# A change to a kernel

A Trainium2 kernel in raw Bass. Each change is traced through the code before it is run; then its result is given, and at the end why.

## The inputs

From the reference program:

~~~python
kernel_name = 'mk_decoder_preln_d1_seqx_r4_fb8ff1'
~~~

The reference program's inputs, by name, type and shape:

~~~text
x: float32 [64, 128, 256]
ctx_1024: float32 [64, 128, 256]
mask_BxSxS2_ik1: int32 [64, 128, 128]
L0_attn_w_q: float32 [256, 256]
L0_attn_w_k: float32 [256, 64]
L0_attn_w_v: float32 [256, 64]
L0_attn_w_o: float32 [256, 256]
L0_attn_g: float32 [256]
L0_xattn_Wq: float32 [1024, 256]
L0_xattn_bq: float32 [1024]
L0_xattn_Wk: float32 [1024, 256]
L0_xattn_bk: float32 [1024]
L0_xattn_Wv: float32 [1024, 256]
L0_xattn_bv: float32 [1024]
L0_xattn_Wo: float32 [256, 1024]
L0_xattn_bo: float32 [256]
L0_ffn_weight: float32 [256, 256]
L0_ffn_bias: float32 [256]
~~~

## The kernel

This version passes the check below. Parts that the changes do not touch are left out, as marked.

~~~python
from contextlib import ExitStack
import numpy as np
import concourse.bass as bass
from concourse import mybir
F32 = mybir.dt.float32
F32R = mybir.dt.float32r
BF16 = mybir.dt.bfloat16
I32 = mybir.dt.int32
ALU = mybir.AluOpType
ACT = mybir.ActivationFunctionType
AX_X = mybir.AxisListType.X
P = 128
B, S, D = 64, 128, 256
KC = D // P
PAIR = 2
UNITS = B // PAIR
HEADS, KV, DH = 16, 4, 16
DX = 1024
XC = DX // P
GROUPS = 4
W = PAIR * D
# ... lines 22 to 33 left out
MAGIC = 1.5 * 2.0 ** 20
# ... lines 35 to 46 stand in the diff
    def back(self, k):
        return Step(self.n - k, self.mod - k)
    def live(self):
        return not isinstance(self.n, int) or 0 <= self.n < UNITS
def at_least(eng, sem, n):
    if not isinstance(n, int) or n > 0:
        eng.wait_ge(sem, n)
# ... lines 54 to 65 left out
def decoder_layer(nc, x_d, ctx_d, mask_d, wq_d, wk_d, wv_d, wo_d, g_d, Wq_d, bq_d, Wk_d, bk_d,
                  Wv_d, bv_d, Wo_d, bo_d, fw_d, fb_d, const_d, out_d):
    with ExitStack() as stack:
        def sb(name, shape, dt=F32):
            return stack.enter_context(nc.sbuf_tensor(name, [P] + shape, dt))
        def sem(name):
            return stack.enter_context(nc.semaphore(name))
        const = sb("const", [C_END])
        ident = const[:, C_ID:C_ID + P]
        rope_q = const[:, C_RQ:C_RQ + P]
        rope_k = const[:, C_RK:C_RK + 2 * P].rearrange("p (v n) -> p v n", v=2)
        ident_bf = sb("ident_bf", [P], BF16)
# ... lines 78 to 88 stand in the diff
        u_0 = sb("u_0", [1])
# ... lines 90 to 96 stand in the diff
        x = sb("x", [4, PAIR, D])
# ... lines 98 to 100 left out
        stats = sb("stats", [3, PAIR, 6])
# ... lines 102 to 111 stand in the diff
        kS = sb("kS", [2, 2, 2, PAIR, P], F32R)
        V = sb("V", [2, PAIR, KV, 2 * DH])
        top = sb("top", [PAIR, GROUPS, 2, 2])
        topN = sb("topN", [PAIR, 2, P], BF16)
        topT = sb("topT", [PAIR, 2, P], BF16)
# ... lines 117 to 124 stand in the diff
        e_bias = sb("e_bias", [2, PAIR])
        a = sb("a", [2, PAIR, P])
# ... lines 127 to 133 stand in the diff
        inv_scale = sb("inv_scale", [PAIR * NB])
# ... lines 135 to 143 stand in the diff
        Wk = place_a[:, XC * D:].rearrange("p (j n) -> p j n", **chunks)
        Wv = place_b[:, 0:XC * D].rearrange("p (j n) -> p j n", **chunks)
        Wo = place_b[:, XC * D:].rearrange("p (j n) -> p j n", j=KC)
# ... lines 147 to 153 stand in the diff
        x1, x1b, xn2, xn3 = (place_c[:, k * 2 * W:(k + 1) * 2 * W]
                             .rearrange("p (r b n) -> p r b n", r=2, b=PAIR) for k in range(4))
# ... lines 156 to 162 stand in the diff
        y_out = [sem(f"y_out{r}") for r in range(2)]
        stacked = [sem(f"stacked{r}") for r in range(2)]
        attn_in, Wo_in, score_in, value_in, rest_in = (
# ... lines 166 to 171 stand in the diff
        rstd_done = [sem(f"rstd_done{i}") for i in range(3)]
        xn_done = [sem(f"xn_done{i}") for i in range(3)]
        v_done = sem("v_done")
        high_done = [sem("q_high_done"), sem("k_high_done")]
        low_done = [sem("q_low_done"), sem("k_low_done")]
        s1_done = [sem(f"s1_done{b}") for b in range(PAIR)]
        max_done = [sem(f"max_done{b}") for b in range(PAIR)]
        hi_done = [sem(f"hi_done{b}") for b in range(PAIR)]
        top_done = [sem(f"top_done{b}") for b in range(PAIR)]
        s2_done = [sem(f"s2_done{b}") for b in range(PAIR)]
# ... lines 182 to 188 stand in the diff
        quant = sem("quant")
        quo_done, rnd_done = sem("quo_done"), sem("rnd_done")
        xd_done = sem("xd_done")
        set_pool, set_dve = sem("set_pool"), sem("set_dve")
        set_pe, set_act = sem("set_pe"), sem("set_act")
# ... lines 194 to 197 left out
        block = stack.enter_context(nc.Block())
# ... lines 199 to 205 stand in the diff
                return w.rearrange("(c p) n -> p c n", c=c)
            def row_everywhere(v):
                return v.rearrange("(a n) -> a n", a=1).broadcast_to([P, D])
            def load_x(t):
                at_least(sp, out["wo"], t.n - 3)
                sp.dma_start(x[:, t.mod, :, :], x_u[t.n]).then_inc(x_in[t.mod], 16)
            load_x(Step(0, 0))
            sp.dma_start(const[:], const_d).then_inc(attn_in, 16)
# ... lines 214 to 221 stand in the diff
                sp.dma_start(b_cols[:, n, :], b_d.rearrange("(p j) -> p j", j=XC)).then_inc(score_in, 16)
            for w, w_d, arrived in ((Wq, Wq_d, score_in), (Wk, Wk_d, score_in), (Wv, Wv_d, value_in)):
                sp.dma_start(w[:], w_d.rearrange("(p j) n -> p j n", j=XC)).then_inc(arrived, 16)
            sp.dma_start(y_bias[:], row_everywhere(bo_d)).then_inc(rest_in, 16)
            sp.dma_start(f_bias[:], row_everywhere(fb_d)).then_inc(rest_in, 16)
            sp.dma_start(fw[:], rows(fw_d, KC)).then_inc(rest_in, 16)
            sp.dma_start(wo[:], rows(wo_d, KC)).then_inc(rest_in, 16)
# ... lines 229 to 268 left out
        def _(pe):
            mm, tr = nc.tensor.matmul, nc.tensor.transpose
            def score_side():
# ... lines 272 to 278 left out
                pe.wait_ge(set_act, 1)
                for c in range(KC):
                    for j in range(XC):
# ... lines 282 to 288 stand in the diff
                              start=(j == 0), stop=(j == XC - 1))
                for j in range(XC):
                    last = mm(ps_s[:, 1, D:D + 1], b_wide[:, 0, j, :], b_cols[:, 0, j:j + 1],
                              start=(j == 0), stop=(j == XC - 1))
                for c in range(KC):
                    for j in range(XC):
                        last = mm(ps_s[:, 1, D + 1 + c:D + 2 + c], Wk[:, j, c * P:(c + 1) * P],
# ... lines 296 to 305 stand in the diff
                                  WoT[:, j, :], start=(j == 0), stop=(j == XC - 1))
                last.then_inc(set_pe, 1)
                for j in range(XC):
                    last = mm(ps_f[:, 3, 0:D], b_wide[:, 1, j, :], WoT[:, j, :],
# ... lines 310 to 334 stand in the diff
                v = t.back(lag)
                if not v.live():
                    return
                at_least(pe, ready, count(v))
                bank_free(t, name)
                for c in range(KC):
                    for b in range(PAIR):
                        k = c * PAIR + b
                        last = tr(bank(name)[:, k * P:(k + 1) * P], src(v, b, c), ident)
                last.then_inc(done[name], 1)
            def products(t, lag, name, lhsT, w, waits):
                v = t.back(lag)
                if not v.live():
                    return
                for sm in waits:
                    at_least(pe, sm, v.n + 1)
                bank_free(t, name)
                for b in range(PAIR):
                    for c in range(KC):
# ... lines 354 to 359 stand in the diff
                    return
                r = v.mod % 2
                if b == 0:
                    pe.wait_ge(stacked[r], STACK * (v.n - r) + 2 * STACK)
# ... lines 364 to 373 left out
            def transpose_max(t, b):
                v = t.back(2)
                if not v.live():
                    return
                name = f"mT{b}"
                pe.wait_ge(top_done[b], v.n + 1)
                bank_free(t, name)
                to = bank(name)[:, 0:P].bitcast(BF16)
                for ch in range(2):
                    last = tr(to[:, ch * P:(ch + 1) * P], topN[:, b, ch, :], ident_bf[:])
                last.then_inc(done[name], 1)
            def scores(t, b):
# ... lines 386 to 390 left out
                for g in range(GROUPS):
                    for h in range(2):
                        to = ps_s[:, g, h * 256:(h + 1) * 256]
# ... lines 394 to 396 left out
            def weighted_values(t, b):
                v = t.back(2)
                if not v.live():
                    return
# ... lines 401 to 407 stand in the diff
                    last = mm(bank(name)[32 * kv:32 * kv + 32, :], V[:, v.mod % 2, b, kv, :], pr,
                              start=True, stop=True)
                last.then_inc(done[name], 1)
            def transpose_out(t, b):
# ... lines 412 to 417 left out
                for k in range(4):
                    last = tr(bank(name)[:, k * P:(k + 1) * P], O[:, b, k * P:(k + 1) * P], ident)
                last.then_inc(done[name], 1)
            def step(t):
# ... lines 422 to 457 stand in the diff
                    pe.wait_ge(out["ot0"], t.n - 2)
                transposes(t, 3, "snT", lambda v, b, c: s[:, b, c * P:(c + 1) * P],
                           out["ot1"], lambda v: v.n + 1)
                v = t.back(4)
                if v.live():
                    pe.wait_ge(out["G"], v.n + 1)
                    bank_free(t, "e")
                    for b in range(PAIR):
                        for c in range(KC):
# ... lines 467 to 479 stand in the diff
                    bank_free(t, "aT")
                    for b in range(PAIR):
                        last = tr(bank("aT")[:, b * P:(b + 1) * P], a[:, v.mod % 2, b, :], ident)
                    last.then_inc(done["aT"], 1)
                weighted_values(t, 1)
                v = t.back(4)
                if v.live():
                    pe.wait_ge(out["aT"], v.n + 1)
                    pe.wait_ge(out["U"], v.n + 1)
                    bank_free(t, "au")
                    for b in range(PAIR):
# ... lines 491 to 503 stand in the diff
            def copy(to, src):
                return nc.scalar.activation(to, src, ACT.Copy)
            def score_side():
                for g in range(GROUPS):
                    act.wait_ge(set_pe, g + 1)
# ... lines 509 to 515 stand in the diff
                v = t.back(lag)
                if v.live():
                    act.wait_ge(done[name], v.n + 1)
# ... lines 519 to 524 stand in the diff
                    act.wait_ge(done[f"mT{b}"], v.n + 1)
                    at_least(act, s2_done[b], 4 * v.n)
                    copy(topT[:, b, :, :], bank(f"mT{b}")[:, 0:P].bitcast(BF16))\
                        .then_inc(out[f"mT{b}"], 1)
            def exps(t, b):
                v = t.back(2)
                if v.live():
                    at_least(act, done[f"pv{b}"], v.n)
                    for g in range(GROUPS):
                        act.wait_ge(s2_done[b], 4 * v.n + g + 1)
                        nc.scalar.activation(prob[:, b, g, :, :, :], ps_s[:, g, :], ACT.Exp,
                                             scale=INV_SQRT_D).then_inc(exp_done[b], 1)
            def take_values(t, b):
                v = t.back(2)
                if v.live():
                    act.wait_ge(done[f"pv{b}"], v.n + 1)
                    at_least(act, done[f"ot{b}"], v.n)
                    copy(O[:, b, :], bank(f"pv{b}")).then_inc(out[f"pv{b}"], 1)
            def step(t):
# ... lines 544 to 555 stand in the diff
                    at_least(act, done["e"], v.n - 1)
                    for c in range(KC):
                        last = nc.scalar.activation(GT[:, v.mod % 2, c, :, :],
# ... lines 559 to 569 stand in the diff
                    act.wait_ge(e_bias_done, v.n + 1)
                    at_least(act, done["aT"], v.n - 1)
                    at_least(act, a_rec_done, v.n - 1)
                    for b in range(PAIR):
                        last = nc.scalar.activation(a[:, r, b, :], em[:, r, b, :], ACT.Exp,
                                                    scale=INV_SQRT_DX, bias=e_bias[:, r, b:b + 1],
# ... lines 576 to 590 stand in the diff
# ... lines 591 to 594 left out
        def _(dve):
# ... lines 596 to 614 left out
            def round_to_step(m):
# ... lines 616 to 621 stand in the diff
                    .then_inc(set_dve, 1)
                V_.tensor_copy(ident_bf[:], ident).then_inc(set_dve, 1)
                V_.tensor_copy(sel[:], const[:, C_SEL:C_END].rearrange("p (g v n) -> p g v n",
# ... lines 625 to 631 stand in the diff
                V_.tensor_copy(G_bias[:], ps_s[:, 1, D + 1:D + 1 + KC]).then_inc(set_dve, 1)
            def value_side():
# ... lines 634 to 636 left out
                for c in range(KC):
                    V_.tensor_tensor(wo[:, c, c * P:(c + 1) * P], wo[:, c, c * P:(c + 1) * P], ident,
                                     ALU.add).then_inc(set_dve, 1)
# ... lines 640 to 654 stand in the diff
# ... lines 655 to 666 left out
            def normalise(n, v, src, to):
                r = v.mod % 2
                dve.wait_ge(rstd_done[n], v.n + 1)
                for b in range(PAIR):
                    last = V_.tensor_scalar(to[:, b, :], src[:, b, :], mv[:, n, r, b, 0:1],
                                            rstd[:, n, r, b:b + 1], ALU.subtract, ALU.mult)
                last.then_inc(xn_done[n], 1)
            def maxima(t, b):
# ... lines 675 to 684 left out
                part = topN[:, b, :, :].rearrange("p c (g v two) -> p g c v two", g=GROUPS, two=2)
# ... lines 686 to 689 left out
            def divide_by_sums(t, b):
# ... lines 691 to 696 left out
                V_.reciprocal(O_rec[:, b, :].unsqueeze(2), heads[:, :, DH:DH + 1]).then_inc(rec_done, 1)
                at_least(dve, done["snT"], v.n)
                dve.wait_ge(rec_done, 2 * v.n + b + 1)
                V_.tensor_tensor(s[:, b, :].rearrange("p (h d) -> p h d", d=DH), heads[:, :, 0:DH],
                                 wide(O_rec[:, b, :].unsqueeze(2), [P, HEADS, DH]), ALU.mult)\
                    .then_inc(out[name], 1)
# ... lines 703 to 714 stand in the diff
                w = t.back(5)
# ... lines 716 to 735 stand in the diff
# ... lines 736 to 742 left out
# ... lines 743 to 748 stand in the diff
                if v.live():
                    r = v.mod % 2
                    dve.wait_ge(mask_in[r], 8 * (v.n - r) + 16)
                    V_.tensor_scalar(masked[:, r, :], mask[:, r, :], 0, None, ALU.is_equal)\
# ... lines 753 to 766 stand in the diff
# ... lines 767 to 773 left out
                if w.live():
                    q = w.mod % 2
                    dve.wait_ge(done["wo"], w.n + 1)
                    at_least(dve, x1b_done, w.n - 1)
                    V_.tensor_tensor(x1[:, q, :, :], bank("wo"), x[:, w.mod, :, :], ALU.add)\
                        .then_inc(out["wo"], 1)
# ... lines 780 to 783 left out
                if w.live():
                    dve.wait_ge(out["wo"], w.n + 1)
                    start_moments(1, x1[:, q, :, :])
                if v.live():
                    dve.wait_ge(e_max_done, v.n + 1)
                    V_.tensor_scalar(e_bias[:, r, :], e_top[:, r, :], -INV_SQRT_DX, None, ALU.mult)\
# ... lines 790 to 798 stand in the diff
                    at_least(dve, done["trx2"], v.n - 1)
                    normalise(1, v, x1[:, r, :, :], xn2[:, r, :, :])
                    dve.wait_ge(xn_done[1], v.n + 1)
# ... lines 802 to 814 stand in the diff
                    at_least(dve, x2b_done, v.n - 1)
                    for b in range(PAIR):
                        last = V_.scalar_tensor_tensor(x2[:, r, b, :], bank("au")[:, b * D:(b + 1) * D],
                                                       a_rec[:, r, b:b + 1], x1b[:, r, b, :],
                                                       ALU.mult, ALU.add)
                    last.then_inc(out["au"], 1)
                    dve.wait_ge(out["au"], v.n + 1)
# ... lines 822 to 829 left out
                    V_.tensor_tensor(y[:, r, :, :], bank("ffn"), x2b[:, r, :, :], ALU.add)\
# ... lines 831 to 833 left out
        def _(pool):
            G_ = nc.gpsimd
# ... lines 836 to 845 left out
            def to_values(m, to):
                pool.wait_ge(quant, QUANT * m + 6)
                G_.tensor_tensor(rnd[:], rnd[:], step_c[:], ALU.subtract).then_inc(rnd_done, 1)
                pool.wait_ge(rnd_done, m + 1)
                G_.tensor_tensor(blocks(to), rnd[:], wide(scale[:].unsqueeze(2), FLAT),
                                 ALU.mult).then_inc(xd_done, 1)
# ... lines 852 to 858 stand in the diff
                    r = v.mod % 2
                    pool.wait_ge(var_done[n], v.n + 1)
# ... lines 861 to 890 stand in the diff
                    r = v.mod % 2
                    at_least(pool, out["ffn"], v.n - 1)
# ... lines 893 to 896 left out
def shape_constants():
# ... lines 898 to 903 left out
    rows = np.tile(rope.T, (P // DH, 1))
# ... lines 905 to 910 left out
    for g in range(GROUPS):
        for h in range(2):
            at = C_SEL + (2 * g + h) * P
# ... lines 914 to 934 left out
~~~

## The check

Each version is built for the chip and then run in the instruction-level simulator with its race detector on. The run must end, and the outputs must be finite and agree with the reference within bounds. A version can fail by a data race, a semaphore race, a deadlock, NaN or inf, wrong values, a read of memory that it has not written, or a refusal by the build. The simulator fills memory that was never written with NaN and refuses most reads of bytes that still belong to an earlier tile.

## Change 1, to the kernel above

~~~diff
--- before.py
+++ after.py
@@ -35,12 +35,13 @@
 TIE = 2.0 ** -19
 EXPONENT = 0x7F800000
 C_ID, C_RQ, C_RK, C_SEL, C_END = 0, P, 2 * P, 4 * P, 12 * P
-FILLS = [("q", 1), ("kv", 1), ("mT0", 2), ("ot0", 3),
-         ("ot1", 3), ("G", 4), ("snT", 3), ("e", 4),
-         ("pv0", 2), ("wo", 3), ("mT1", 2), ("trc", 3),
-         ("U", 3), ("aT", 4), ("pv1", 2), ("au", 4),
-         ("trd", 5), ("trx2", 3), ("trx", 0), ("ffn", 5)]
-NAMES = [f for f, _ in FILLS]
+FILLS = [("q", 1, 0), ("kv", 1, 1), ("mT0", 2, 2), ("ot0", 3, 3), ("ot1", 3, 0),
+         ("V", 1, 2), ("G", 4, 1), ("snT", 3, 2), ("e", 4, 3), ("trc", 3, 1), ("pv0", 2, 0),
+         ("mT1", 2, 2), ("wo", 3, 3), ("trx", 0, 1), ("U", 3, 0), ("trd", 5, 2),
+         ("aT", 4, 3), ("pv1", 2, 1), ("au", 4, 2), ("trx2", 3, 0), ("ffn", 5, 3)]
+NAMES = [name for name, _, _ in FILLS]
+BANK = {name: at for name, _, at in FILLS}
+PARTED = {"snT": 0, "trd": 1, "trx2": 0, "trx": 2}
 class Step:
     def __init__(self, n, mod):
         self.n, self.mod = n, mod % 4
@@ -78,11 +79,14 @@
         sel = sb("sel", [GROUPS, 2, P], BF16)
         g_col = sb("g_col", [KC])
         wq = sb("wq", [KC, D])
-        wk = sb("wk", [KC, KV * DH])
-        wv = sb("wv", [KC, KV * DH])
+        wkv = sb("wkv", [KC, 2 * KV * DH])
         wo = sb("wo", [KC, D])
+        wq_HL = sb("wq_HL", [2, KC, D], F32R)
+        wkv_HL = sb("wkv_HL", [2, KC, 2 * KV * DH], F32R)
+        wo_HL = sb("wo_HL", [2, KC, D], F32R)
+        M_HL = sb("M_HL", [2, KC, D], F32R)
+        wdT_HL = sb("wdT_HL", [2, KC, D], F32R)
         b_cols = sb("b_cols", [3, XC])
-        M = sb("M", [KC, D])
         N = sb("N", [KC, D])
         G_bias = sb("G_bias", [KC])
         u_row = sb("u_row", [D])
@@ -90,7 +94,6 @@
         y_bias = sb("y_bias", [D])
         f_bias = sb("f_bias", [D])
         fw = sb("fw", [KC, D])
-        wdT = sb("wdT", [KC, D])
         minus_half = sb("minus_half", [PAIR])
         fill = sb("fill", [PAIR * P])
         carrier = sb("carrier", [2])
@@ -102,10 +105,11 @@
         mv = sb("mv", [3, 2, PAIR, 2])
         var = sb("var", [3, 2, PAIR])
         rstd = sb("rstd", [3, 2, PAIR])
-        xn = sb("xn", [2, PAIR, D])
-        xnT = sb("xnT", [2, KC, PAIR * P])
-        qT = sb("qT", [2, 2, PAIR, P])
-        kT = sb("kT", [2, 2, PAIR, P])
+        xn = sb("xn", [PAIR, D])
+        xnT = sb("xnT", [2, KC, PAIR * P], F32R)
+        qT = sb("qT", [2, PAIR, P])
+        kT = sb("kT", [2, PAIR, P])
+        kvT = sb("kvT", [PAIR, P])
         qHL = sb("qHL", [2, 2, 2, PAIR, P], F32R)
         kHL = sb("kHL", [2, 2, 2, PAIR, P], F32R)
         qS = sb("qS", [2, GROUPS, 2, PAIR, P], F32R)
@@ -117,8 +121,9 @@
         O = sb("O", [PAIR, 4 * P])
         O_rec = sb("O_rec", [PAIR, HEADS])
         s = sb("s", [PAIR, D])
-        sT = sb("sT", [2, KC, PAIR, P])
+        sT = sb("sT", [2, KC, PAIR, P], F32R)
         u_prod = sb("u_prod", [PAIR, D])
+        u_sum = sb("u_sum", [PAIR])
         u = sb("u", [2, PAIR])
         em = sb("em", [2, PAIR, P])
         e_top = sb("e_top", [2, PAIR])
@@ -127,7 +132,7 @@
         a_sum = sb("a_sum", [2, PAIR])
         a_rec = sb("a_rec", [2, PAIR])
         aT = sb("aT", [2, PAIR, P])
-        x2 = sb("x2", [2, PAIR, D])
+        xn2T = sb("xn2T", [2, KC, PAIR * P], F32R)
         x2b = sb("x2b", [2, PAIR, D])
         amax = sb("amax", [PAIR * NB])
         scale = sb("scale", [PAIR * NB])
@@ -135,9 +140,10 @@
         quo = sb("quo", [PAIR * NB, BLOCK])
         step_c = sb("step_c", [PAIR * NB, BLOCK])
         rnd = sb("rnd", [PAIR * NB, BLOCK])
-        xd = sb("xd", [2, PAIR, D])
-        xdT = sb("xdT", [2, KC, PAIR, P])
+        xd = sb("xd", [PAIR, D])
+        xdT = sb("xdT", [2, KC, PAIR, P], F32R)
         y = sb("y", [2, PAIR, D])
+        staged = sb("staged", [3, W])
         place_a, place_b, place_c = (sb(f"place_{n}", [4 * W * 2]) for n in "abc")
         chunks = dict(j=XC, n=D)
         Wq = place_a[:, 0:XC * D].rearrange("p (j n) -> p j n", **chunks)
@@ -147,7 +153,7 @@
         WoT = place_c[:, 0:XC * D].rearrange("p (j n) -> p j n", **chunks)
         b_wide = place_c[:, XC * D:].rearrange("p (v j n) -> p v j n", v=2, j=XC)
         prob = place_a[:, :].rearrange("p (b g v c q) -> p b g v c q", b=PAIR, g=GROUPS, v=2, c=2)
-        xn2T = place_b[:, 0:2 * W].rearrange("p (r c n) -> p r c n", r=2, c=KC)
+        x2 = place_b[:, 0:2 * W].rearrange("p (r b n) -> p r b n", r=2, b=PAIR)
         GT, ctxT = (place_b[:, k * 2 * W:(k + 1) * 2 * W]
                     .rearrange("p (r c b n) -> p r c b n", r=2, c=KC, b=PAIR) for k in (1, 2))
         U = place_b[:, 6 * W:].rearrange("p (r b n) -> p r b n", r=2, b=PAIR)
@@ -156,7 +162,7 @@
         ps_s = stack.enter_context(nc.psum_tensor("ps_s", [P, GROUPS, 512], F32))
         ps_f = stack.enter_context(nc.psum_tensor("ps_f", [P, 4, 512], F32))
         def bank(name):
-            return ps_f[:, NAMES.index(name) % 4, :]
+            return ps_f[:, BANK[name], :]
         x_in = [sem(f"x_in{r}") for r in range(4)]
         cx_in = [sem(f"cx_in{r}") for r in range(2)]
         mask_in = [sem(f"mask_in{r}") for r in range(2)]
@@ -166,6 +172,7 @@
             sem(f"{n}_in") for n in ("attn", "Wo", "score", "value", "rest"))
         done = {f: sem(f"{f}_done") for f in NAMES}
         out = {f: sem(f"{f}_out") for f in NAMES}
+        low = {f: sem(f"{f}_low") for f in PARTED}
         st_done = [sem(f"st_done{i}") for i in range(3)]
         mv_done = [sem(f"mv_done{i}") for i in range(3)]
         var_done = [sem(f"var_done{i}") for i in range(3)]
@@ -182,7 +189,7 @@
         exp_done = [sem(f"exp_done{b}") for b in range(PAIR)]
         rec_done = sem("rec_done")
         x1b_done, x2b_done = sem("x1b_done"), sem("x2b_done")
-        u_done = sem("u_done")
+        u_sum_done, u_done = sem("u_sum_done"), sem("u_done")
         masked_done, where_done = sem("masked_done"), sem("where_done")
         e_max_done, e_bias_done = sem("e_max_done"), sem("e_bias_done")
         a_done, a_rec_done = sem("a_done"), sem("a_rec_done")
@@ -199,7 +206,7 @@
         K_ROWS = slice(0, KV * DH)
         STACK = 24 * 16 // 2
         QUANT = 6
-        SET_DVE = 12
+        SET_DVE = 19
         @block.sync
         def _(sp):
             def rows(w, c):
@@ -214,8 +221,9 @@
             sp.dma_start(g_col[:], g_d.rearrange("(c p) -> p c", p=P),
                          allow_slow_non_contiguous=True).then_inc(attn_in, 16)
             sp.dma_start(wq[:], rows(wq_d, KC)).then_inc(attn_in, 16)
-            sp.dma_start(wk[:], rows(wk_d, KC)).then_inc(attn_in, 16)
-            sp.dma_start(wv[:], rows(wv_d, KC)).then_inc(attn_in, 16)
+            for n, w_d in enumerate((wk_d, wv_d)):
+                sp.dma_start(wkv[:, :, n * KV * DH:(n + 1) * KV * DH], rows(w_d, KC))\
+                    .then_inc(attn_in, 16)
             load_x(Step(1, 1))
             sp.dma_start(Wo[:], rows(Wo_d, KC)).then_inc(Wo_in, 16)
             for n, b_d in enumerate((bq_d, bk_d, bv_d)):
@@ -282,7 +290,7 @@
                         last = mm(ps_s[:, 0, c * D:(c + 1) * D], Wq[:, j, c * P:(c + 1) * P],
                                   Wk[:, j, :], start=(j == 0), stop=(j == XC - 1))
                 last.then_inc(set_pe, 1)
-                pe.wait_ge(set_dve, 4)
+                pe.wait_ge(set_dve, 7)
                 pe.wait_ge(set_act, 2)
                 for j in range(XC):
                     last = mm(ps_s[:, 1, 0:D], b_wide[:, 0, j, :], Wq[:, j, :],
@@ -296,10 +304,10 @@
                                   b_cols[:, 0, j:j + 1], start=(j == 0), stop=(j == XC - 1))
                 last.then_inc(set_pe, 1)
                 pe.wait_ge(set_act, 4)
-                pe.wait_ge(set_dve, 8)
+                pe.wait_ge(set_dve, 12)
             def value_side():
                 pe.wait_ge(value_in, 16)
-                pe.wait_ge(out["kv"], 2)
+                pe.wait_ge(out["trx"], 3)
                 for c in range(KC):
                     for j in range(XC):
                         last = mm(ps_f[:, 1, c * D:(c + 1) * D], Wv[:, j, c * P:(c + 1) * P],
@@ -310,25 +318,25 @@
                               start=(j == 0), stop=(j == XC - 1))
                 last.then_inc(set_pe, 1)
                 pe.wait_ge(xd_done, 1)
-                pe.wait_ge(set_dve, SET_DVE)
+                pe.wait_ge(set_dve, SET_DVE - 1)
                 for c in range(KC):
                     for o in range(KC):
                         last = tr(ps_f[:, 3, c * D + o * P:c * D + (o + 1) * P],
-                                  xd[:, 1, o, c * P:(c + 1) * P], ident)
+                                  xd[:, o, c * P:(c + 1) * P], ident)
                 last.then_inc(set_pe, 1)
-                pe.wait_ge(set_act, 5)
+                pe.wait_ge(set_dve, SET_DVE)
             pe.wait_ge(attn_in, 16 * 5)
-            pe.wait_ge(set_dve, 3)
+            pe.wait_ge(set_dve, 6)
             def bank_free(t, name):
                 n = NAMES.index(name)
                 while True:
-                    n -= 4
+                    n -= 1
                     if n < 0:
                         n, t = n + len(FILLS), t.back(1)
                     if isinstance(t.n, int) and t.n < 0:
                         return
-                    before, lag = FILLS[n]
-                    if t.back(lag).live():
+                    before, lag, at = FILLS[n]
+                    if at == BANK[name] and t.back(lag).live():
                         at_least(pe, out[before], t.n - lag + 1)
                         return
             def transposes(t, lag, name, src, ready, count, dtype=F32):
@@ -354,6 +362,11 @@
                         last = mm(bank(name)[:, b * D:(b + 1) * D], lhsT(v, b, c), w[:, c, :],
                                   start=(c == 0), stop=(c == KC - 1))
                 last.then_inc(done[name], 1)
+            def product_of_parts(to, lhsT, rhs):
+                terms = [(i, j, c) for c in range(KC) for i, j in ((0, 0), (0, 1), (1, 0))]
+                for n, (i, j, c) in enumerate(terms):
+                    last = mm(to, lhsT(i, c), rhs(j, c), start=(n == 0), stop=(n == len(terms) - 1))
+                return last
             def scores_for_max(t, b):
                 v = t.back(2)
                 if not v.live():
@@ -401,7 +414,7 @@
                 name = f"pv{b}"
                 pe.wait_ge(exp_done[b], 4 * v.n + 4)
                 if b == 0:
-                    pe.wait_ge(v_done, v.n + 1)
+                    pe.wait_ge(out["V"], v.n + 1)
                 bank_free(t, name)
                 for kv in range(KV):
                     pr = prob[:, b, kv // 2::2, kv % 2, :, :].rearrange("p g c q -> p c g q")
@@ -422,36 +435,35 @@
                 scores_for_max(t, 0)
                 v = t.back(1)
                 if v.live():
-                    r = v.mod % 2
-                    pe.wait_ge(out["trx"], v.n + 1)
+                    pe.wait_ge(low["trx"], v.n + 1)
                     bank_free(t, "q")
                     for ch in range(2):
-                        for c in range(KC):
-                            last = mm(bank("q")[:, ch * 256:(ch + 1) * 256], wq[:, c, ch * P:(ch + 1) * P],
-                                      xnT[:, r, c, :], start=(c == 0), stop=(c == KC - 1))
+                        last = product_of_parts(bank("q")[:, ch * 256:(ch + 1) * 256],
+                                                lambda i, c: wq_HL[:, i, c, ch * P:(ch + 1) * P],
+                                                lambda j, c: xnT[:, j, c, :])
                     last.then_inc(done["q"], 1)
                     bank_free(t, "kv")
-                    for b in range(PAIR):
-                        for c in range(KC):
-                            mm(bank("kv")[:, 256 + 64 * b:320 + 64 * b],
-                               xnT[:, r, c, b * P:(b + 1) * P], wv[:, c, :],
-                               start=(c == 0), stop=(c == KC - 1))
-                    for c in range(KC):
-                        last = mm(bank("kv")[0:KV * DH, 0:256], wk[:, c, :], xnT[:, r, c, :],
-                                  start=(c == 0), stop=(c == KC - 1))
-                    last.then_inc(done["kv"], 1)
+                    product_of_parts(bank("kv")[:, 0:256], lambda i, c: wkv_HL[:, i, c, :],
+                                     lambda j, c: xnT[:, j, c, :]).then_inc(done["kv"], 1)
                 transpose_max(t, 0)
                 transpose_out(t, 0)
                 transpose_out(t, 1)
                 scores(t, 0)
-                v = t.back(4)
-                if v.live():
-                    pe.wait_ge(out["trx2"], v.n + 1)
+                v = t.back(1)
+                if v.live():
+                    pe.wait_ge(v_done, v.n + 1)
+                    bank_free(t, "V")
+                    for b in range(PAIR):
+                        last = tr(bank("V")[:, b * P:(b + 1) * P], kvT[:, b, :], ident)
+                    last.then_inc(done["V"], 1)
+                v = t.back(4)
+                if v.live():
+                    pe.wait_ge(low["trx2"], v.n + 1)
                     bank_free(t, "G")
                     for c in range(KC):
-                        for k in range(KC):
-                            last = mm(bank("G")[:, c * 256:(c + 1) * 256], M[:, k, c * P:(c + 1) * P],
-                                      xn2T[:, v.mod % 2, k, :], start=(k == 0), stop=(k == KC - 1))
+                        last = product_of_parts(bank("G")[:, c * 256:(c + 1) * 256],
+                                                lambda i, k: M_HL[:, i, k, c * P:(c + 1) * P],
+                                                lambda j, k: xn2T[:, j, k, :])
                     last.then_inc(done["G"], 1)
                 scores_for_max(t, 1)
                 if t.back(3).live():
@@ -467,13 +479,25 @@
                             last = mm(bank("e")[:, b * P:(b + 1) * P], GT[:, v.mod % 2, c, b, :],
                                       ctxT[:, v.mod % 2, c, b, :], start=(c == 0), stop=(c == KC - 1))
                     last.then_inc(done["e"], 1)
-                weighted_values(t, 0)
-                products(t, 3, "wo", lambda v, b, c: sT[:, v.mod % 2, c, b, :], wo, [out["snT"]])
-                transpose_max(t, 1)
                 transposes(t, 3, "trc", lambda v, b, c: cx[:, v.mod % 2, b, c * P:(c + 1) * P],
                            cx_in[t.back(3).mod % 2], lambda v: 8 * (v.n - v.mod % 2) + 16)
+                weighted_values(t, 0)
+                transpose_max(t, 1)
                 scores(t, 1)
+                v = t.back(3)
+                if v.live():
+                    pe.wait_ge(low["snT"], v.n + 1)
+                    bank_free(t, "wo")
+                    for b in range(PAIR):
+                        last = product_of_parts(bank("wo")[:, b * D:(b + 1) * D],
+                                                lambda i, c: sT[:, i, c, b, :],
+                                                lambda j, c: wo_HL[:, j, c, :])
+                    last.then_inc(done["wo"], 1)
+                transposes(t, 0, "trx", lambda v, b, c: xn[:, b, c * P:(c + 1) * P],
+                           xn_done[0], lambda v: v.n + 1)
                 products(t, 3, "U", lambda v, b, c: ctxT[:, v.mod % 2, c, b, :], N, [out["trc"]])
+                transposes(t, 5, "trd", lambda v, b, c: xd[:, b, c * P:(c + 1) * P],
+                           xd_done, lambda v: v.n + 2)
                 v = t.back(4)
                 if v.live():
                     pe.wait_ge(a_done, v.n + 1)
@@ -491,13 +515,17 @@
                         last = mm(bank("au")[:, b * D:(b + 1) * D], aT[:, v.mod % 2, b, :],
                                   U[:, v.mod % 2, b, :], start=True, stop=True)
                     last.then_inc(done["au"], 1)
-                transposes(t, 5, "trd", lambda v, b, c: xd[:, v.mod % 2, b, c * P:(c + 1) * P],
-                           xd_done, lambda v: v.n + 2)
                 transposes(t, 3, "trx2", lambda v, b, c: xn2[:, v.mod % 2, b, c * P:(c + 1) * P],
                            xn_done[1], lambda v: v.n + 1)
-                transposes(t, 0, "trx", lambda v, b, c: xn[:, v.mod % 2, b, c * P:(c + 1) * P],
-                           xn_done[0], lambda v: v.n + 1)
-                products(t, 5, "ffn", lambda v, b, c: xdT[:, v.mod % 2, c, b, :], wdT, [out["trd"]])
+                v = t.back(5)
+                if v.live():
+                    pe.wait_ge(low["trd"], v.n + 1)
+                    bank_free(t, "ffn")
+                    for b in range(PAIR):
+                        last = product_of_parts(bank("ffn")[:, b * D:(b + 1) * D],
+                                                lambda i, c: xdT[:, i, c, b, :],
+                                                lambda j, c: wdT_HL[:, j, c, :])
+                    last.then_inc(done["ffn"], 1)
             steps(pe, step, score_side, value_side)
         @block.scalar
         def _(act):
@@ -509,7 +537,7 @@
                     copy(WoT[:, 2 * g:2 * g + 2, :], ps_s[:, g, :]).then_inc(set_act, 1)
             def value_side():
                 act.wait_ge(set_pe, 9)
-                copy(wdT[:], ps_f[:, 3, :]).then_inc(set_act, 1)
+                copy(wdT_HL[:, 0, :, :], ps_f[:, 3, :]).then_inc(set_act, 1)
                 act.wait_ge(set_dve, SET_DVE)
             act.wait_ge(set_pool, 5)
             def take(t, lag, name, to, free):
@@ -519,6 +547,20 @@
                     for sm in free:
                         at_least(act, sm, v.n - 1)
                     copy(to(v.mod % 2), bank(name)).then_inc(out[name], 1)
+            def take_parts(t, lag, name, to, reader):
+                v = t.back(lag)
+                if v.live():
+                    slot = PARTED[name]
+                    act.wait_ge(done[name], v.n + 1)
+                    at_least(act, done[reader], v.n)
+                    copy(to, bank(name))
+                    if name == "snT":
+                        at_least(act, low["trx2"], v.n)
+                    elif name == "trx2":
+                        act.wait_ge(low["snT"], v.n + 1)
+                    else:
+                        at_least(act, low[name], v.n)
+                    copy(staged[:, slot, :], bank(name)).then_inc(out[name], 1)
             def take_max(t, b):
                 v = t.back(2)
                 if v.live():
@@ -544,12 +586,24 @@
                 v = t.back(1)
                 if v.live():
                     act.wait_ge(done["kv"], v.n + 1)
+                    at_least(act, done["V"], v.n)
+                    copy(kvT[:], bank("kv")[:, 0:256]).then_inc(v_done, 1)
+                take_max(t, 0)
+                if v.live():
+                    r = v.mod % 2
+                    at_least(act, stacked[r], STACK * (v.n - r))
+                    act.wait_ge(out["q"], v.n + 1)
+                    copy(qHL[:, r, 0, :, :, :], qT[:]).then_inc(high_done[0], 1)
+                    act.wait_ge(out["kv"], v.n + 1)
+                    copy(kHL[K_ROWS, r, 0, :, :, :], kT[K_ROWS]).then_inc(high_done[1], 1)
+                exps(t, 0)
+                if v.live():
+                    act.wait_ge(done["V"], v.n + 1)
                     at_least(act, done["pv1"], v.n - 1)
                     copy(V[:, v.mod % 2, :, :, 0:DH],
-                         bank("kv")[:, 256:384].rearrange("p (b k d) -> p b k d", b=PAIR, k=KV))\
-                        .then_inc(v_done, 1)
-                take_max(t, 0)
-                exps(t, 0)
+                         bank("V")[:, 0:256].rearrange("p (b v k d) -> p b v k d", b=PAIR, v=2,
+                                                       k=KV)[:, :, 1, :, :])\
+                        .then_inc(out["V"], 1)
                 v = t.back(4)
                 if v.live():
                     act.wait_ge(done["G"], v.n + 1)
@@ -559,11 +613,22 @@
                                                     bank("G")[:, c * 256:(c + 1) * 256],
                                                     ACT.Identity, bias=G_bias[:, c:c + 1])
                     last.then_inc(out["G"], 1)
-                take(t, 3, "snT", lambda r: sT[:, r, :, :, :], [done["wo"]])
+                take_parts(t, 3, "snT", sT[:, 0, :, :, :], "wo")
+                v = t.back(4)
+                if v.live():
+                    r = v.mod % 2
+                    act.wait_ge(done["e"], v.n + 1)
+                    act.wait_ge(u_done, v.n + 1)
+                    at_least(act, a_done, v.n - 1)
+                    for b in range(PAIR):
+                        last = nc.scalar.activation(em[:, r, b, :], bank("e")[:, b * P:(b + 1) * P],
+                                                    ACT.Identity, bias=u[:, r, b:b + 1])
+                    last.then_inc(out["e"], 1)
+                take(t, 3, "trc", lambda r: ctxT[:, r, :, :, :], [done["e"], done["U"]])
                 take_values(t, 0)
                 take_max(t, 1)
-                take(t, 3, "trc", lambda r: ctxT[:, r, :, :, :], [done["e"], done["U"]])
                 exps(t, 1)
+                take_parts(t, 0, "trx", xnT[:, 0, :, :], "kv")
                 v = t.back(4)
                 if v.live():
                     r = v.mod % 2
@@ -576,15 +641,14 @@
                                                     accum_out=a_sum[:, r, b:b + 1])
                     last.then_inc(a_done, 1)
                 take(t, 3, "U", lambda r: U[:, r, :, :], [done["au"]])
+                take_parts(t, 5, "trd", xdT[:, 0, :, :, :], "ffn")
                 v = t.back(4)
                 if v.live():
                     act.wait_ge(done["aT"], v.n + 1)
                     at_least(act, done["au"], v.n - 1)
                     copy(aT[:, v.mod % 2, :, :], bank("aT")[:, 0:256]).then_inc(out["aT"], 1)
                 take_values(t, 1)
-                take(t, 5, "trd", lambda r: xdT[:, r, :, :, :], [done["ffn"]])
-                take(t, 3, "trx2", lambda r: xn2T[:, r, :, :], [done["G"]])
-                take(t, 0, "trx", lambda r: xnT[:, r, :, :], [done["kv"]])
+                take_parts(t, 3, "trx2", xn2T[:, 0, :, :], "G")
             steps(act, step, score_side, value_side)
         def wide(ap, shape):
             return ap.broadcast_to(shape)
@@ -616,6 +680,11 @@
                 dve.wait_ge(quant, QUANT * m + 5)
                 V_.scalar_tensor_tensor(rnd[:], quo[:], -TIE, step_c[:], ALU.add, ALU.add)\
                     .then_inc(quant, 1)
+            def split(w_, parts, n):
+                V_.tensor_copy(parts[:, 0, :, :], w_).then_inc(set_dve, 1)
+                dve.wait_ge(set_dve, n)
+                V_.tensor_tensor(parts[:, 1, :, :], w_, parts[:, 0, :, :].bitcast(F32), ALU.subtract)\
+                    .then_inc(set_dve, 1)
             def score_side():
                 dve.wait_ge(score_in, 16 * 5)
                 V_.tensor_copy(b_wide[:], wide(b_cols[:, 1:3, :].unsqueeze(3), [P, 2, XC, P]))\
@@ -625,7 +694,7 @@
                                                                        g=GROUPS, v=2))\
                     .then_inc(set_dve, 1)
                 dve.wait_ge(set_pe, 5)
-                V_.tensor_copy(M[:], ps_s[:, 0, :]).then_inc(set_dve, 1)
+                split(ps_s[:, 0, :].rearrange("p (c n) -> p c n", c=KC), M_HL, 10)
                 dve.wait_ge(set_pe, 6)
                 V_.tensor_copy(u_row[:], ps_s[:, 1, 0:D])
                 V_.tensor_copy(u_0[:], ps_s[:, 1, D:D + 1])
@@ -640,15 +709,24 @@
                 power_below(0)
                 grid_step(0)
                 round_to_step(0)
+                dve.wait_ge(set_dve, 14)
+                split(wo[:], wo_HL, 15)
                 dve.wait_ge(set_pe, 7)
                 V_.tensor_copy(N[:], ps_f[:, 1, :]).then_inc(set_dve, 1)
                 dve.wait_ge(set_pe, 8)
                 V_.tensor_tensor(y_bias[:], ps_f[:, 3, 0:D], y_bias[:], ALU.add).then_inc(set_dve, 1)
+                dve.wait_ge(set_act, 5)
+                V_.tensor_tensor(wdT_HL[:, 1, :, :],
+                                 ps_f[:, 3, :].rearrange("p (c n) -> p c n", c=KC),
+                                 wdT_HL[:, 0, :, :].bitcast(F32), ALU.subtract).then_inc(set_dve, 1)
                 dve.wait_ge(set_dve, SET_DVE)
             dve.wait_ge(attn_in, 16 * 5)
-            for w_ in (wq, wv, wk):
+            for w_ in (wq, wkv):
                 V_.tensor_tensor(w_[:], w_[:], wide(g_col[:].unsqueeze(2), [P, KC, w_.shape[2]]),
                                  ALU.mult).then_inc(set_dve, 1)
+            dve.wait_ge(set_dve, 2)
+            split(wq[:], wq_HL, 3)
+            split(wkv[:], wkv_HL, 5)
             dve.wait_ge(set_pool, 5)
             def carry_wait():
                 V_.tensor_copy(carrier[:, 0:1], carrier[:, 1:2])
@@ -703,12 +781,10 @@
             def step(t):
                 maxima(t, 0)
                 v = t.back(1)
-                r = v.mod % 2
-                if v.live():
-                    at_least(dve, stacked[r], STACK * (v.n - r))
-                    at_least(dve, low_done[0], v.n - 1)
+                if v.live():
+                    at_least(dve, low_done[0], v.n)
                     dve.wait_ge(done["q"], v.n + 1)
-                    V_.tensor_tensor(qT[:, r, :, :, :].rearrange("p c b n -> p (c b) n"),
+                    V_.tensor_tensor(qT[:].rearrange("p c b n -> p (c b) n"),
                                      bank("q").rearrange("p (k n) -> p k n", n=P),
                                      wide(rope_q.unsqueeze(1), [P, 4, P]), ALU.mult)\
                         .then_inc(out["q"], 1)
@@ -716,20 +792,14 @@
                 if w.live():
                     normalise(2, w, x2[:, w.mod % 2, :, :], xn3[:, w.mod % 2, :, :])
                 if v.live():
-                    dve.wait_ge(out["q"], v.n + 1)
-                    V_.tensor_copy(qHL[:, r, 0, :, :, :], qT[:, r, :, :, :]).then_inc(high_done[0], 1)
-                    at_least(dve, low_done[1], v.n - 1)
+                    at_least(dve, low_done[1], v.n)
                     dve.wait_ge(v_done, v.n + 1)
-                    V_.tensor_tensor(kT[K_ROWS, r, :, :, :],
+                    V_.tensor_tensor(kT[K_ROWS],
                                      wide(bank("kv")[K_ROWS, 0:256].rearrange("p (b n) -> p b n", b=PAIR)
                                           .unsqueeze(1), [KV * DH, 2, PAIR, P]),
                                      wide(rope_k[K_ROWS].unsqueeze(2), [KV * DH, 2, PAIR, P]), ALU.mult)\
                         .then_inc(out["kv"], 1)
                 divide_by_sums(t, 0)
-                if v.live():
-                    dve.wait_ge(out["kv"], v.n + 1)
-                    V_.tensor_copy(kHL[K_ROWS, r, 0, :, :, :], kT[K_ROWS, r, :, :, :])\
-                        .then_inc(high_done[1], 1)
                 divide_by_sums(t, 1)
                 if w.live():
                     dve.wait_ge(xn_done[2], w.n + 1)
@@ -743,6 +813,9 @@
                 if t.live():
                     finish_moments(0, t, 1.0 + RMS_EPS, LN_EPS * RMS_EPS)
                 maxima(t, 1)
+                if t.live():
+                    at_least(dve, done["trx"], t.n)
+                    normalise(0, t, x[:, t.mod, :, :], xn[:])
                 if w.live():
                     power_below(w.n + 1)
                 v = t.back(4)
@@ -753,14 +826,6 @@
                         .then_inc(masked_done, 1)
                 if w.live():
                     grid_step(w.n + 1)
-                if v.live():
-                    dve.wait_ge(done["e"], v.n + 1)
-                    dve.wait_ge(u_done, v.n + 1)
-                    at_least(dve, a_done, v.n - 1)
-                    for b in range(PAIR):
-                        last = V_.tensor_scalar(em[:, r, b, :], bank("e")[:, b * P:(b + 1) * P],
-                                                u[:, r, b:b + 1], u_0[:, 0:1], ALU.add, ALU.add)
-                    last.then_inc(out["e"], 1)
                 if w.live():
                     round_to_step(w.n + 1)
                 if v.live():
@@ -790,9 +855,6 @@
                         .then_inc(e_bias_done, 1)
                 if w.live():
                     finish_moments(1, w, 1.0, LN_EPS)
-                if t.live():
-                    at_least(dve, done["trx"], t.n - 1)
-                    normalise(0, t, x[:, t.mod, :, :], xn[:, t.mod % 2, :, :])
                 v = t.back(3)
                 if v.live():
                     r = v.mod % 2
@@ -802,13 +864,20 @@
                     for b in range(PAIR):
                         last = V_.scalar_tensor_tensor(u_prod[:, b, :], xn2[:, r, b, :], 1.0, u_row[:],
                                                        ALU.mult, ALU.mult,
-                                                       accum_out=u[:, r, b:b + 1])
-                    last.then_inc(u_done, 1)
+                                                       accum_out=u_sum[:, b:b + 1])
+                    last.then_inc(u_sum_done, 1)
                 v = t.back(4)
                 if v.live():
                     r = v.mod % 2
                     dve.wait_ge(a_done, v.n + 1)
                     V_.reciprocal(a_rec[:, r, :], a_sum[:, r, :]).then_inc(a_rec_done, 1)
+                v = t.back(3)
+                if v.live():
+                    dve.wait_ge(u_sum_done, v.n + 1)
+                    V_.tensor_scalar(u[:, v.mod % 2, :], u_sum[:], u_0[:, 0:1], None, ALU.add)\
+                        .then_inc(u_done, 1)
+                v = t.back(4)
+                if v.live():
                     dve.wait_ge(done["au"], v.n + 1)
                     dve.wait_ge(a_rec_done, v.n + 1)
                     dve.wait_ge(x1b_done, v.n + 1)
@@ -852,7 +921,7 @@
             def value_side():
                 pool.wait_ge(rest_in, 16 * 4)
                 to_quotients(0, fw[:])
-                to_values(0, xd[:, 1, :, :])
+                to_values(0, xd[:])
                 pool.wait_ge(set_dve, SET_DVE)
             def root(n, v):
                 if v.live():
@@ -861,30 +930,46 @@
                     at_least(pool, xn_done[n], v.n - 1)
                     G_.tensor_tensor(rstd[:, n, r, :], var[:, n, r, :], minus_half[:], ALU.pow)\
                         .then_inc(rstd_done[n], 1)
+            def take_low(t, lag, name, parts):
+                v = t.back(lag)
+                if v.live():
+                    pool.wait_ge(out[name], v.n + 1)
+                    G_.tensor_tensor(parts[1], staged[:, PARTED[name], :], parts[0].bitcast(F32),
+                                     ALU.subtract).then_inc(low[name], 1)
+            def by_part(ap, pattern):
+                return [ap[:, part].rearrange(pattern) for part in range(2)]
+            xnT_parts = by_part(xnT, "p c n -> p (c n)")
+            sT_parts = by_part(sT, "p c b n -> p (c b n)")
+            xn2T_parts = by_part(xn2T, "p c n -> p (c n)")
+            xdT_parts = by_part(xdT, "p c b n -> p (c b n)")
             def step(t):
                 v = t.back(1)
                 if v.live():
                     r = v.mod % 2
                     for n, (full, parts, rows) in enumerate(((qT, qHL, slice(0, P)), (kT, kHL, K_ROWS))):
                         pool.wait_ge(high_done[n], v.n + 1)
-                        G_.tensor_tensor(parts[rows, r, 1, :, :, :], full[rows, r, :, :, :],
+                        G_.tensor_tensor(parts[rows, r, 1, :, :, :], full[rows],
                                          parts[rows, r, 0, :, :, :].bitcast(F32), ALU.subtract)\
                             .then_inc(low_done[n], 1)
                 v = t.back(5)
                 if v.live():
                     to_quotients(v.n + 1, xn3[:, v.mod % 2, :, :])
                 root(0, t)
-                if v.live():
-                    at_least(pool, done["trd"], v.n - 1)
-                    to_values(v.n + 1, xd[:, v.mod % 2, :, :])
+                take_low(t, 3, "snT", sT_parts)
+                if v.live():
+                    at_least(pool, done["trd"], v.n)
+                    to_values(v.n + 1, xd[:])
                 v = t.back(3)
                 root(1, v)
+                take_low(t, 0, "trx", xnT_parts)
                 if v.live():
                     r = v.mod % 2
                     at_least(pool, out["au"], v.n - 1)
                     G_.tensor_tensor(x1b[:, r, :, :], x1[:, r, :, :],
                                      wide(y_bias[:].unsqueeze(1), [P, PAIR, D]), ALU.add)\
                         .then_inc(x1b_done, 1)
+                take_low(t, 5, "trd", xdT_parts)
+                take_low(t, 3, "trx2", xn2T_parts)
                 v = t.back(4)
                 root(2, v)
                 if v.live():
~~~

### Trace

1. Hunks in order, without judgement.
- `FILLS` gains explicit banks and a "V" fill; `BANK` and `PARTED` are new.
- Buffers: `wkv` replaces `wk`/`wv`; `*_HL` pairs replace `M` and `wdT`; `xn`, `xd`, `qT`, `kT` lose their two slots; `kvT`, `u_sum`, `staged` are new; `x2` and `xn2T` swap places.
- Semaphores `low[...]` and `u_sum_done` are new; `SET_DVE` goes from 12 to 19.
- SP: the wk and wv loads go into `wkv`.
- PE: set-up thresholds change, `value_side` waits on `out["trx"]`, `bank_free` is rewritten, q/kv/G/wo/ffn use `product_of_parts`, V is transposed, and trc, trx, trd move.
- ACT: `take_parts`, the high copies, `kvT` and the em bias arrive, and V is now copied from `bank("V")`.
- DVE: `split` arrives, `normalise(0)` moves earlier, and the em work leaves.
- Pool: `take_low`, and single-slot `xd`.

2. Do the set-up counts still add up? wq and wkv give 2; `split(wq[:], wq_HL, 3)` gives 3 and 4; `split(wkv[:], wkv_HL, 5)` gives 5 and 6. PE waits 6. Then b_wide 7, ident_bf 8, sel 9, M 10 and 11, G_bias 12; PE waits 7 and 12. Value side: the two identity adds give 13 and 14, wo 15 and 16, N 17, y_bias 18, wdT low 19. The wait of 14 before the wo split, and PE's `SET_DVE - 1` = 18 before it rewrites bank 3, both match.

3. Is SBUF exhausted? The new HL pairs add 4+2+4+4+4 KiB, `staged` 6 KiB and `kvT` 1 KiB; M, wdT and the halved buffers give back about 12 KiB. Net growth is about 13 KiB, and the total cannot be formed because declarations are left out. Operands: PE takes F32R on both sides of each `product_of_parts`, Pool's `take_low` touches only `staged` and the SBUF parts, and a 512-column F32 bank is respected.

4. `staged` slot 0 serves both snT and trx2. At step 3, snT of unit 0 needs no earlier low; trx2 of unit 0 waits `low["snT"]` 1. At step 4, snT of unit 1 waits `low["trx2"]` 1. The two alternate, and each Pool read ends before the next ACT write. For trx, unit n waits `low["trx"]` n. These hold.

5. Can a part be overwritten under its reader? ACT writes `xnT[:, 0]` for unit t after `done["kv"]` >= t, which covers unit t-1 and the earlier q product. Pool writes part 1 only after `out["trx"]`, hence after that same wait. PE reads after `low["trx"]`. The wo, G and ffn readers follow the same form. Ordered.

6. Single-slot `xn`: DVE waits `done["trx"]` >= t, so unit t-1 has been transposed. Single-slot `xd`: Pool waits `done["trd"]` >= v.n. For v.n = 0 that is no wait, but Pool ended `value_side` with `set_dve` 19, which follows `set_act` 5, which follows `set_pe` 9, the transposes of the weight in `xd`. Covered.

7. u is now read by ACT. At step 5 DVE writes unit 2 into u slot 0, last read for unit 0 by ACT at step 4. DVE has just waited `a_done` 2 (unit 1), and ACT's exp for unit 1 comes after its em reads for unit 0. `u_sum` is read after `u_sum_done`, and `u_0` is added there once. Closed by `dve.wait_ge(a_done, v.n + 1)`.

8. Is there a cycle? kv: PE, ACT kvT, `v_done`, DVE kT, `out["kv"]`, ACT high copy, Pool low. PE's V transpose waits `v_done`, and ACT waits `done["V"]` only after `exps(t, 0)`, whose scores PE issues before V. Pool's `root(0, t)` follows `to_quotients`, while DVE's `normalise(0)` now precedes `power_below`. If `to_quotients` needed `power_below`, this would be a cycle. Its body is left out, but root and to_quotients already stood in that order, and `power_below`, `grid_step`, `round_to_step` form the rounding that follows the quotient by their names. No printed line closes a cycle.

9. Now banks. Steady state: `bank_free` walks back one entry at a time to the previous live entry of the same bank. For pv1 at step 2, the walk meets trx (bank 1, lag 0) and waits `out["trx"]` >= 3. PE issues in the order of the list: trx, U, trd, aT, pv1, au, trx2, ffn. The walk is sound within the steps.

10. `value_side` bypasses `bank_free` and writes banks 1 and 3 directly: `mm(ps_f[:, 1, c * D:(c + 1) * D], Wv[...])`. When does it run? `steps` is left out, but the passing wait was `pe.wait_ge(out["kv"], 2)`. kv has lag 1, so its second take belongs to step 2; the new `pe.wait_ge(out["trx"], 3)` needs the third trx, also step 2. So value_side follows the trx transposes of step 2; being called between steps, it follows all of step 2.

11. Who used bank 1 last in step 2? In the old table kv was at index 1, G 5, wo 9, aT 13 and trx2 17. The last four have lags 4, 3, 4 and 3, so none is live at t = 2, and kv's two takes covered the bank. In the new table bank 1 holds kv (1), G (4), trc (3), trx (0) and pv1 (2). At t = 2, kv unit 1, trx unit 2 and pv1 unit 0 are live. pv1 is the last, from `weighted_values(t, 1)`, after trx.

12. Is the pv1 read finished before value_side writes? The reader is ACT: `act.wait_ge(done[f"pv{b}"], v.n + 1)` then `copy(O[:, b, :], bank(f"pv{b}"))`, incrementing `out["pv1"]` to 1. In ACT's step 2 the order is trx take (`out["trx"]` becomes 3), then `take_values(t, 1)`. Thus `out["trx"]` = 3 comes before the pv1 read and says nothing about it. PE already met that value in `bank_free` for pv1, so value_side's wait adds nothing.

13. Does another wait order them? Value_side's remaining one before the matmuls is `value_in` 16, a weight DMA independent of ACT's read. au, trx2 and ffn are not live at t = 2, so PE waits nothing after pv1. PE can write 512 columns of bank 1 in all quadrants while ACT copies pv1 of unit 0 out. The PSUM page of the Trainium skill says a TensorE write and a ScalarE read of one bank and quadrant at once is a collision, and asks for a semaphore guard by bank. The same overwrite could also put weight products into O.

14. Bank 3 at the same point: ot0, e, wo, aT and ffn have lags 3, 4, 3, 4 and 5, none live in step 2. Only bank 1 is exposed.

15. Weighing: counts, staging and single slots close. The exposed pair is ACT's read of pv1 unit 0 against PE's Wv matmuls in bank 1, with no semaphore between them on any schedule. Wrong values would be a consequence met later than the detector's report. The remaining doubt is the unseen placement in `steps`. The forecast is a data race on PSUM bank 1.

Verdict before the run: it fails with a data race (chance of passing: 8 in 100).

### Result

The version failed with a data race.

~~~text
PsumBankConflict: PSUM bank conflict (core 0): Activation READ(ps_f) and the earlier PE WRITE(ps_f) both use PSUM bank 5, partitions 0-31, and nothing orders them: the earlier instruction is PE instruction #177 and engine Activation is only synchronized with PE instructions through #176.
Prior Instruction I-823 :  PE Matmult wait:S[trx_out]>=3 out=[dt.float32@ps_f_set+512:[[2048, 128], [1, 256]]] in=[dt.float32@place_c_set:[[4096, 128], [1, 256]], dt.float32@place_b_set:[[4096, 128], [1, 128]]] start_tensor_calc=True stop_tensor_calc=False tile_size=(128, 128) tile_position=(0, 0) 
Current Instruction I-3414 : ACT Activation wait:S[pv1_done]>=1 out=[dt.float32@O_set+512:[[1024, 128], [1, 512]]] in=[dt.float32@ps_f_set+512:[[2048, 128], [1, 512]], 0, 1, 0] func=ActivationFunctionType.Copy  update:S[pv1_out]++1
~~~

## Trying a fix

Steps 10 to 13 found this: I-823, the first Wv matmul, waits only for `trx_out` 3 and writes bank 1 of `ps_f`, the message's bank 5, while I-3414 reads `pv1` there. Waiting for `out["pv1"]` 1 covers that read and, through ACT's order, the third trx take.

~~~diff
--- before.py
+++ after.py
@@ -308,5 +308,5 @@
             def value_side():
                 pe.wait_ge(value_in, 16)
-                pe.wait_ge(out["trx"], 3)
+                pe.wait_ge(out["pv1"], 1)
                 for c in range(KC):
                     for j in range(XC):
~~~

Bank 1 is last filled in step 2 by pv1 of unit 0, and `out["pv1"]` reaches 1 when ACT has copied it out. That copy needs only `done["pv1"]` 1, already issued by PE, so no cycle is added. Bank 3 has no live fill in step 2. The remaining risk is a fault first reached in steps 3 to 5, where single-slot buffers and the shared `staged` slots come into use beside left-out lines. Chance of passing: 78 in 100.

The patched version passed the check.

The run confirms that the reader's own increment closes the bank conflict and that the later steps hold in the check; the patched version was not run on a chip. The patch cures the fault with one wait and keeps the whole change. Raising the same wait just before the call of `value_side` would serve equally, but that place is left out.

## Why change 1 failed

The rule is that a TensorE write to a PSUM bank must be ordered after another engine's last read of the earlier contents where the two share a quadrant. The PSUM page of the Trainium skill says that a TensorE write together with a ScalarE read of one bank and quadrant collides, giving an error and wrong data.

Before the change, kv was the only fill of that bank live in step 2, so `pe.wait_ge(out["kv"], 2)` covered its last read.

On a chip the run can therefore end with that error and wrong values in `O` (not run).

The trace in hindsight. The forecast was right. Steps 11 to 13 decided it: the new occupants of bank 1, ACT's order of takes, and the lack of any other wait. Step 8 has one false clause: "ACT waits `done["V"]` only after `exps(t, 0)`". ACT also runs `at_least(act, done["V"], v.n)` before the kvT copy, which asks for the previous unit's V, so no cycle arises. Step 8 also argued about `to_quotients` from names and left-out bodies. The patched version keeps that order, and its pass settles that the check meets no deadlock there. Step 10 inferred the place of `value_side` from thresholds, with `steps` left out; the message agrees. The pass also settles step 3's open space total. The run showed no second fault behind the first.

To carry over. When PSUM fills are moved to other banks, list for every write that bypasses the bank guard which fills are live in that bank at that step. Check that its waits cannot all be met before every reader of those fills on another engine has finished.
